# A change to a kernel

A Trainium2 kernel in raw Bass. Each change is traced through the code before it is run; then its result is given, and at the end why.

## The inputs

From the reference program:

~~~python
kernel_name = 'mk_adj_preln_d2_adj_r2_4ad4a1'
~~~

The reference program's inputs, by name, type and shape:

~~~text
x: float32 [16, 512, 384]
adj: float32 [16, 512, 512]
L0_gnn_Wl: float32 [2, 384, 384]
L0_gnn_bl: float32 [2, 384]
L0_gnn_Ws: float32 [2, 384, 384]
L0_gnn_bs: float32 [2, 384]
L0_gnn_Wr: float32 [2, 384, 384]
L0_gnn_br: float32 [2, 384]
L0_gnn_ln_w: float32 [2, 384]
L0_gnn_ln_b: float32 [2, 384]
L1_gnn_W_left: float32 [2, 384, 384]
L1_gnn_W_right: float32 [2, 384, 384]
L1_gnn_W_lin: float32 [2, 384, 384]
L1_gnn_b_lin: float32 [2, 384]
L1_gnn_ln_a: float32 [2, 384]
L1_gnn_ln_b: float32 [2, 384]
~~~

## The kernel

This version passes the check below. Parts that the changes do not touch are left out, as marked.

~~~python
from contextlib import ExitStack
import concourse.bass as bass
from concourse import mybir
ALU = mybir.AluOpType
ACT = mybir.ActivationFunctionType
AX_X = mybir.AxisListType.X
F32 = mybir.dt.float32
F32R = mybir.dt.float32r
P = 128
LAYERS = 4
NORM_EPS, ATT_EPS, SOFT_EPS, EXP_EPS = 1e-5, 1e-10, 1e-12, 1e-3
MIN_COLS = 256
def sections(last):
    out = []
    for l in range(LAYERS):
        out += [("E", 0, l)] + [("R", 1, 1)] * (l == 2) + [("F", 0, l)] + [("X", 1, 0)] * (l == 0)
        out += [("H", 0, l), ("T", 1, l), ("K", 0, l), ("E", 1, l)]
        out += [("R", 0, l)] * (l % 2) + [("F", 1, l)]
        ahead = l == LAYERS - 1
        out += [("X", 0, 0)] * (ahead and not last) + [("H", 1, l)]
        out += [("T", 0, (l + 1) % LAYERS)] * (not (ahead and last)) + [("K", 1, l)]
    return out + [("R", 1, 3)]
AHEAD = [("X", 0, 0), ("T", 0, 0)]
SOFT, EXPL, BOTH = (0, 1), (2, 3), (0, 1, 2, 3)
class Signal:
    def __init__(self, ctx, nc, name, keys, step=1, ahead=0):
        self.sem = ctx.enter_context(nc.semaphore(name))
        self.index = {k: n for n, k in enumerate(keys)}
        assert len(self.index) == len(keys)
        self.turn, self.step, self.ahead = len(keys), step, ahead
    def credit(self, eng):
        if self.turn > self.ahead:
            eng.sem_inc(self.sem, (self.turn - self.ahead) * self.step)
    def at(self, it, key, back=0):
        return (it + 1) * (self.turn * self.step) + (self.index[key] + 1 - back) * self.step
def program(nc, x, adj, adj_t, wl, bl, ws, bs, wr, br, ln_w, ln_b, w_left, w_right, w_lin, b_lin, ln_a, ln_b2, norm_t, out):
    G, S, D = x.shape
    NT, NC, PAIRS = S // P, D // P, G // 2
    DX = D + 2
    SCALE = float(D) ** -0.5
    LOOP, LAST = sections(False), sections(True)
    DIAG = NT
    def keys(section, layers, n, loop=LOOP):
        return [(b, l, i) for s, b, l in loop if s == section and l in layers for i in range(n)]
    def jobs_of(s, b, l):
        soft = l in SOFT
        if s == "T":
            return [("T", b, l, c) for c in range(NC)]
        if s == "E" and soft:
            return [("U", b, l, t) for t in range(NT)]
        if s == "E":
            return [("M", b, l, i) for i in range(2 * NC)]
        if s == "F" and soft:
            return [("V", b, l, i) for i in range(2 * NT)]
        if s == "F":
            return [("V", b, l, 0), ("V", b, l, 1)] + [(k, b, l, t) for t in range(NT) for k in ("UL", "UR")]
        if s == "H" and soft:
            return [("HS", b, l, t) for t in range(NT)]
        if s == "H":
            return [("V", b, l, 2), ("V", b, l, 3)]
        if s == "K":
            return [("D", b, l, i) for i in range(NT + 1) if soft] + [("C", b, l, t) for t in range(NT)]
        return []
    jobs = [j for s in LOOP for j in jobs_of(*s)]
    bank_of = {j: n % 8 for n, j in enumerate(jobs)}
    def occupants(order):
        held, before = {}, {}
        for turn in (0, 1):
            for j in [j for s in (LOOP if turn == 0 else order) for j in jobs_of(*s)]:
                before[j] = held.get(bank_of[j])
                held[bank_of[j]] = (j, turn)
        return {j: (k[0], 1 - k[1]) for j, k in before.items() if k}
    V_KEYS = [(b, l, i) for k, b, l, i in jobs if k == "V"]
    with ExitStack() as ctx:
        def sb(name, shape, dt=F32):
            return ctx.enter_context(nc.sbuf_tensor(name, shape, dt))
        def signal(name, k, step=1, ahead=0):
            return Signal(ctx, nc, name, k, step, ahead)
        bank = [ctx.enter_context(nc.psum_tensor(f"bank{i}", [P, 512], F32)) for i in range(8)]
        xs = [sb(f"x{b}", [P, NT, D]) for b in range(2)]
        adjs = [sb(f"adj{b}", [P, NT, S]) for b in range(2)]
        adjt = [sb(f"adjT{b}", [P, NT, S]) for b in range(2)]
        hthi = [sb(f"hThi{b}", [P, NC, S], F32R) for b in range(2)]
        htlo = [sb(f"hTlo{b}", [P, NC, S], F32R) for b in range(2)]
        HRING = 2
# ... lines 86 to 90 left out
        athi = sb("attThi", [P, NT + 1, S], F32R)
        atlo = sb("attTlo", [P, NT + 1, S], F32R)
# ... lines 93 to 99 left out
        RING = 2
# ... lines 101 to 105 left out
        gb = sb("gb", [P, 2, D])
# ... lines 107 to 124 left out
        gb_in = signal("gb_in", [1, 3], 32)
        gbt_in = ctx.enter_context(nc.semaphore("gbT_in"))
        stored = [signal(f"stored{b}", ["o"], 16) for b in range(2)]
        full = {k: signal("full_" + k, [(b, l, i) for kk, b, l, i in jobs if kk == k], 1, NC * (k == "T"))
                for k in ("T", "U", "M", "V", "HS", "D", "C", "UL", "UR")}
        masks_done = ctx.enter_context(nc.semaphore("masks_done"))
        mask_step = ctx.enter_context(nc.semaphore("mask_step"))
        const_done = ctx.enter_context(nc.semaphore("const_done"))
        relu_done = signal("relu_done", keys("T", BOTH, NC), 1, NC)
# ... lines 134 to 137 left out
        exp_done = signal("exp_done", keys("F", BOTH, NT))
# ... lines 139 to 143 left out
        rec_done = signal("rec_done", keys("F", SOFT, 1))
        rec2_done = signal("rec2_done", keys("F", SOFT, 1))
        biased_done = signal("biased_done", V_KEYS)
        vhi_done = signal("vhi_done", V_KEYS)
        vlo_done = signal("vlo_done", V_KEYS)
        hs_done = signal("hs_done", keys("H", SOFT, NT))
        dhi_done = signal("dhi_done", keys("K", SOFT, NT + 1))
        dlo_done = signal("dlo_done", keys("K", SOFT, NT + 1))
        mhi_done = signal("mhi_done", keys("E", EXPL, 2 * NC))
        mlo_done = signal("mlo_done", keys("E", EXPL, 2 * NC))
        adjr_done = signal("adjR_done", keys("F", (2,), 1))
        adjl_done = signal("adjL_done", keys("F", EXPL, 1))
        adjl2_done = signal("adjL2_done", keys("F", EXPL, 1))
        right_done = signal("right_done", keys("F", EXPL, NT))
        left_done = signal("left_done", keys("F", EXPL, NT))
        scores_done = signal("scores_done", keys("F", EXPL, NT))
        weighted_done = signal("weighted_done", keys("F", EXPL, NT))
        ahi_done = signal("ahi_done", keys("F", EXPL, NT))
        alo_done = signal("alo_done", keys("F", EXPL, NT))
        rsum_done = signal("rsum_done", keys("K", EXPL, NT))
        rrec_done = signal("rrec_done", keys("K", EXPL, NT))
        ctx_done = signal("ctx_done", keys("K", SOFT, NT))
        ectx_done = signal("ectx_done", keys("K", EXPL, NT))
# ... lines 167 to 170 left out
        root_done = signal("root_done", keys("K", BOTH, 1))
# ... lines 172 to 174 left out
        norm_done = signal("norm_done", keys("K", BOTH, NT))
        gain_done = signal("gain_done", keys("R", BOTH, NT))
        affine_done = signal("affine_done", keys("R", BOTH, NT))
        resid_done = signal("resid_done", keys("R", BOTH, NT))
# ... lines 179 to 183 left out
        xroot_done = signal("xroot_done", x_one, 1, 1)
# ... lines 185 to 187 left out
        wlo_done = [signal(f"wlo_done{s}", [1, 2, 3, 0], 1, 1) for s in range(3)]
        empties = {"T": relu_done, "U": exp_done, "M": mlo_done, "V": biased_done, "HS": hs_done,
                   "D": dlo_done, "UL": left_done, "UR": right_done}
        def w_turn(it, l):
            return it - (l == 0)
        def h_turn(it, b, l):
            return it - ((b, l) == (0, 0))
        def turns(eng, run, own):
            for s in own:
                s.credit(eng)
            for s in AHEAD:
                run(*s, -1, None)
            with eng.Fori(0, PAIRS - 1) as it:
                for s in LOOP:
                    run(*s, it, False)
            for s in LAST:
                run(*s, PAIRS - 1, True)
        block = ctx.enter_context(nc.Block())
        @block.sync
        def _(sp):
            w_dram = lambda s, l: ((wl, wr, ws) if l < 2 else (w_left, w_right, w_lin))[s][l % 2].rearrange("(c p) o -> p c o", p=P)
            b_dram = lambda s, l: ((bl, br, bs) if l < 2 else (None, None, b_lin))[s][l % 2:l % 2 + 1, :].partition_broadcast(P)
            def load_w(s, l, it):
                sp.dma_start(wraw[:, s], w_dram(s, l)).then_inc(w_in[s].sem, 16)
            def load_bias(s, l):
                sp.dma_start(bias[:, s, :], b_dram(s, l)).then_inc(bias_in[s].sem, 16)
            def load_x(b, pair):
                sp.dma_start(xs[b][:, :, :], x[pair * 2 + b].rearrange("(t p) d -> p t d", p=P)).then_inc(x_in[b].sem, 16)
            def load_adj(b, pair):
                sp.dma_start(adjs[b][:, :, :], adj[pair * 2 + b].rearrange("(t p) s -> p t s", p=P)).then_inc(adj_in[b].sem, 16)
            def load_adjt(b, pair):
                sp.dma_start(adjt[b][:, :, :], adj_t[pair * 2 + b].rearrange("(t p) s -> p t s", p=P)).then_inc(adjt_in[b].sem, 16)
# ... lines 220 to 231 left out
            def run(s, b, l, it, last):
                nxt = (l + 1) % LAYERS
                if s == "E" and b == 0 and l in (0, 2):
                    prev = it - (l == 0)
                    sp.wait_ge(affine_done.sem, affine_done.at(prev, (1, 3 if l == 0 else 1, NT - 1)))
                    g_, b_ = (ln_w, ln_b) if l == 0 else (ln_a, ln_b2)
                    sp.dma_start(gb[:, 0, :], g_[1:2, :].partition_broadcast(P)).then_inc(gb_in.sem, 16)
                    sp.dma_start(gb[:, 1, :], b_[1:2, :].partition_broadcast(P)).then_inc(gb_in.sem, 16)
                if s == "F" and b == 0:
                    for w in range(3):
                        sp.wait_ge(whi_done[w].sem, whi_done[w].at(w_turn(it, l), l))
                        sp.wait_ge(wlo_done[w].sem, wlo_done[w].at(w_turn(it, l), l))
                        load_w(w, nxt, it)
                if s == "H" and b == 1:
                    if l in SOFT:
                        sp.wait_ge(hs_done.sem, hs_done.at(it, (1, l, NT - 1)))
                    else:
                        sp.wait_ge(biased_done.sem, biased_done.at(it, (1, l, NT - 1)))
                    for w in range(3):
                        if w == 2 or nxt in SOFT:
                            load_bias(w, nxt)
                if s == "H" and l == LAYERS - 1 and not last:
                    sp.wait_ge(right_done.sem, right_done.at(it, (b, l, NT - 1)))
                    load_adj(b, it + 1)
                    sp.wait_ge(left_done.sem, left_done.at(it, (b, l, NT - 1)))
                    sp.wait_ge(weighted_done.sem, weighted_done.at(it, (b, l, NT - 1)))
                    load_adjt(b, it + 1)
                if s == "R" and l == LAYERS - 1:
                    sp.wait_ge(resid_done.sem, resid_done.at(it, (b, l, NT - 1)))
                    sp.dma_start(out[it * 2 + b].rearrange("(t p) d -> p t d", p=P), xs[b][:, :, :]).then_inc(stored[b].sem, 16)
                    sp.wait_ge(stored[b].sem, stored[b].at(it, "o"))
                    if not last:
                        load_x(b, it + 1)
            with sp.Fori(0, PAIRS - 1) as it:
                for s in LOOP:
                    run(*s, it, False)
            for s in LAST:
                run(*s, PAIRS - 1, True)
        @block.tensor
        def _(pe):
            before = {False: occupants(LOOP), True: occupants(LAST)}
            def open_bank(job, it, last):
                if last is not None:
                    (k, b, l, i), turn = before[last][job]
                    s = empties[k] if k != "C" else ctx_done if l in SOFT else ectx_done
                    if not (k == "M" and job[0] in ("UL", "UR")):
                        pe.wait_ge(s.sem, s.at(it - turn, (b, l, i)))
                return bank[bank_of[job]]
            def split_product(dst, terms):
                total = 3 * len(terms)
                k = 0
                for shi, slo, rhi, rlo in terms:
                    for a, c in ((shi, rhi), (shi, rlo), (slo, rhi)):
                        ins = pe.matmul(dst, a, c, start=(k == 0), stop=(k == total - 1))
                        k += 1
                return ins
            def wait_h(b, l, it):
                pe.wait_ge(hthi_done.sem, hthi_done.at(h_turn(it, b, l), (b, l, NC - 1)))
                pe.wait_ge(htlo_done.sem, htlo_done.at(h_turn(it, b, l), (b, l, NC - 1)))
            def wait_w(s, l, it):
                pe.wait_ge(whi_done[s].sem, whi_done[s].at(w_turn(it, l), l))
                pe.wait_ge(wlo_done[s].sem, wlo_done[s].at(w_turn(it, l), l))
            def rows_times_w(job, b, t, s, it, last):
                dst = open_bank(job, it, last)
                cols = slice(t * P, (t + 1) * P)
                split_product(dst[:, 0:D], [(hthi[b][:, c, cols], htlo[b][:, c, cols], whi[:, s, c, :], wlo[:, s, c, :])
                                            for c in range(NC)]).then_inc(full[job[0]].sem, 1)
# ... lines 299 to 310 left out
                        ins.then_inc(full["T"].sem, 1)
# ... lines 312 to 327 left out
                                                  for c in range(NC)]).then_inc(full["M"].sem, 1)
# ... lines 329 to 358 left out
                        ins.then_inc(full["D"].sem, 1)
# ... lines 360 to 369 left out
                                                    for a, v in pairs]).then_inc(full["C"].sem, 1)
# ... lines 371 to 379 left out
                                                     for j in range(NT)]).then_inc(full["C"].sem, 1)
# ... lines 381 to 383 left out
        def source_of(kind, b, l, i):
            return bank[bank_of[(kind, b, l, i)]]
        @block.scalar
        def _(act):
            def split_w(s, l, it):
                act.wait_ge(w_in[s].sem, w_in[s].at(it, l))
                act.activation(whi[:, s], wraw[:, s], ACT.Copy).then_inc(whi_done[s].sem, 1)
            def value_hi(b, l, i, it):
                dst = vhi[:, i, :] if l in SOFT else linhi[:, i, 0:D]
                act.wait_ge(biased_done.sem, biased_done.at(it, (b, l, i)))
                act.activation(dst, biased[:, biased_done.index[(b, l, i)] % RING, :], ACT.Copy).then_inc(vhi_done.sem, 1)
            def att_hi(b, l, t, it):
                act.wait_ge(weighted_done.sem, weighted_done.at(it, (b, l, t)))
                act.activation(athi[:, t, :], e[:, t, :], ACT.Copy).then_inc(ahi_done.sem, 1)
            def run(s, b, l, it, last):
                soft = l in SOFT
                if s == "X" or (s, l) == ("R", 1):
                    ph = 0 if s == "X" else 1
                    act.wait_ge(xoff_done.sem, xoff_done.at(it, (b, ph)))
                    if s == "X":
                        pt = (0, 0) if b == 1 else (1, 3)
                        if last is not None:
                            act.wait_ge(relu_done.sem, relu_done.at(h_turn(it, *pt), (*pt, NC - 1)))
                            act.wait_ge(resid_done.sem, resid_done.at(it - b, (b, 3, NT - 1)))
                    for t in range(NT):
                        act.activation(n[:, t, :], xs[b][:, t, :], ACT.Identity, bias=xvec["off"][:, b, ph, t:t + 1],
                                       scale=xvec["root"][:, b, ph, t:t + 1]).then_inc(xnorm_done.sem, 1)
                if s == "T":
                    for c in range(NC):
                        act.wait_ge(full["T"].sem, full["T"].at(it, (b, l, c)))
                        act.wait_ge(hthi_done.sem, hthi_done.at(it, (b, l, c), HRING))
                        act.wait_ge(htlo_done.sem, htlo_done.at(it, (b, l, c), HRING))
                        if l % 2:
                            g = l // 2
                            act.activation(htf[:, relu_done.index[(b, l, c)] % HRING, :], source_of("T", b, l, c)[:, :], ACT.Relu, bias=gbt[:, g, 1, c:c + 1],
                                           scale=gbt[:, g, 0, c:c + 1]).then_inc(relu_done.sem, 1)
                        else:
                            act.activation(htf[:, relu_done.index[(b, l, c)] % HRING, :], source_of("T", b, l, c)[:, :], ACT.Relu).then_inc(relu_done.sem, 1)
                if s == "E" and not soft:
                    for i in range(2 * NC):
                        act.wait_ge(full["M"].sem, full["M"].at(it, (b, l, i)))
                        act.activation(mhi[:, i, :], source_of("M", b, l, i)[:, :], ACT.Copy).then_inc(mhi_done.sem, 1)
                if s == "E" and soft:
                    for t in range(NT):
                        act.wait_ge(nmax_done.sem, nmax_done.at(it, (b, l, t)))
                        if t == 0:
                            act.wait_ge(diag_done.sem, diag_done.at(it, (b, l, 0), 1))
                            act.wait_ge(alo_done.sem, alo_done.at(it - 1, (1, 3, NT - 1)))
                        act.activation(e[:, t, :], source_of("U", b, l, t)[:, :], ACT.Exp, bias=vecs["nmax"][:, b, l, t:t + 1],
                                       scale=SCALE, accum_out=vecs["esum"][:, b, l, t:t + 1]).then_inc(exp_done.sem, 1)
                if s == "F" and soft:
                    for i in range(2 * NT):
                        value_hi(b, l, i, it)
                if s == "F" and not soft:
                    value_hi(b, l, 0, it)
                    value_hi(b, l, 1, it)
                    for t in range(NT):
                        act.wait_ge(scores_done.sem, scores_done.at(it, (b, l, t)))
                        act.activation(e[:, t, :], e[:, t, :], ACT.Exp, scale=SCALE).then_inc(exp_done.sem, 1)
                        if t > 0:
                            att_hi(b, l, t - 1, it)
                if s == "H" and b == 1:
                    k, i = ("V", 2 * NT - 1) if soft else ("M", 2 * NC - 1)
                    act.wait_ge(full[k].sem, full[k].at(it, (b, l, i)))
                    split_w(0, (l + 1) % LAYERS, it)
                    split_w(1, (l + 1) % LAYERS, it)
                if s == "H" and not soft:
                    att_hi(b, l, NT - 1, it)
                    value_hi(b, l, 2, it)
                    value_hi(b, l, 3, it)
                if s == "K":
                    if b == 1:
                        k, i = ("HS", NT - 1) if soft else ("V", NT - 1)
                        act.wait_ge(full[k].sem, full[k].at(it, (b, l, i)))
                        split_w(2, (l + 1) % LAYERS, it)
                    if soft:
                        for i in range(NT + 1):
                            act.wait_ge(full["D"].sem, full["D"].at(it, (b, l, i)))
                            act.activation(athi[:, i, :], source_of("D", b, l, i)[:, :], ACT.Copy).then_inc(dhi_done.sem, 1)
                    else:
                        for t in range(NT):
                            act.wait_ge(rrec_done.sem, rrec_done.at(it, (b, l, t)))
                            act.activation(n[:, t, :], source_of("C", b, l, t)[:, 0:D], ACT.Copy,
                                           scale=vecs["rec"][:, b, l, t:t + 1]).then_inc(ectx_done.sem, 1)
                    act.wait_ge(off_done.sem, off_done.at(it, (b, l, 0)))
                    for t in range(NT):
                        act.activation(n[:, t, :], n[:, t, :], ACT.Identity, bias=vecs["off"][:, b, l, t:t + 1],
                                       scale=vecs["rs"][:, b, l, t:t + 1]).then_inc(norm_done.sem, 1)
            for s in range(3):
                split_w(s, 0, -1)
# ... lines 474 to 476 left out
        def _(dve):
            def add_bias(b, l, i, it):
                slot = i // NT if l in SOFT else 2
                dve.wait_ge(full["V"].sem, full["V"].at(it, (b, l, i)))
                if i % NT == 0:
                    dve.wait_ge(bias_in[slot].sem, bias_in[slot].at(w_turn(it, l), l))
                dve.wait_ge(vhi_done.sem, vhi_done.at(it, (b, l, i), RING))
                dve.wait_ge(vlo_done.sem, vlo_done.at(it, (b, l, i), RING))
                dve.tensor_tensor(biased[:, biased_done.index[(b, l, i)] % RING, :], source_of("V", b, l, i)[:, 0:D],
                                  bias[:, slot, :], ALU.add).then_inc(biased_done.sem, 1)
            def att_lo(b, l, t, it):
                dve.wait_ge(ahi_done.sem, ahi_done.at(it, (b, l, t)))
                dve.tensor_tensor(atlo[:, t, :], e[:, t, :], athi[:, t, :].bitcast(F32), ALU.subtract).then_inc(alo_done.sem, 1)
            def norm_x(b, ph, it):
                for t in range(NT):
                    dve.bn_stats(stats[:, t, :], xs[b][:, t, :]).then_inc(xstats_done.sem, 1)
                dve.wait_ge(xstats_done.sem, xstats_done.at(it, (b, ph, NT - 1)))
                dve.tensor_copy(carrier[:, :], stats[:, NT - 1, 0:1])
                for t in range(NT):
                    dve.bn_aggr(xmv[:, b, ph, t, :], stats[:, t, :]).then_inc(xaggr_done.sem, 1)
                dve.wait_ge(xaggr_done.sem, xaggr_done.at(it, (b, ph, NT - 1)))
                dve.tensor_scalar(xvec["va"][:, b, ph, :], xmv[:, b, ph, :, 1], NORM_EPS, None, ALU.add).then_inc(xva_done.sem, 1)
                dve.wait_ge(xroot_done.sem, xroot_done.at(it, (b, ph)))
                dve.scalar_tensor_tensor(out=xvec["off"][:, b, ph, :], in0=xmv[:, b, ph, :, 0], scalar=-1.0,
                                         in1=xvec["root"][:, b, ph, :], op0=ALU.mult, op1=ALU.mult).then_inc(xoff_done.sem, 1)
            def run(s, b, l, it, last):
                soft = l in SOFT
# ... lines 504 to 520 left out
                        dve.tensor_tensor(mlo[:, i, :], source_of("M", b, l, i)[:, :], mhi[:, i, :].bitcast(F32),
                                          ALU.subtract).then_inc(mlo_done.sem, 1)
                if s == "F" and soft:
                    if l == 0:
                        dve.wait_ge(adj_in[b].sem, adj_in[b].at(it - 1, "a"))
                    for i in range(2 * NT):
# ... lines 527 to 531 left out
                        else:
# ... lines 533 to 535 left out
                            dve.tensor_tensor_reduce(diag_scratch[:, :], e[:, t, t * P:(t + 1) * P], ident[:, :], 1.0, 0.0,
                                                     ALU.mult, ALU.add, v["diag"][:, t:t + 1]).then_inc(diag_done.sem, 1)
                    dve.scalar_tensor_tensor(out=v["den"], in0=v["esum"], scalar=ATT_EPS, in1=v["dsum"],
                                             op0=ALU.mult, op1=ALU.add).then_inc(den_done.sem, 1)
                    dve.wait_ge(den_done.sem, den_done.at(it, (b, l, 0)))
                    dve.reciprocal(v["rec"], v["den"]).then_inc(rec_done.sem, 1)
                    dve.wait_ge(rec_done.sem, rec_done.at(it, (b, l, 0)))
                    dve.tensor_tensor(v["rec2"], v["rec"], v["rec"], ALU.mult).then_inc(rec2_done.sem, 1)
                if s == "F" and not soft:
                    add_bias(b, l, 0, it)
                    add_bias(b, l, 1, it)
                    if l == 2:
                        dve.wait_ge(adjr_done.sem, adjr_done.at(it, (b, l, 0)))
                    dve.wait_ge(adjl2_done.sem, adjl2_done.at(it, (b, l, 0)))
                    for t in range(NT):
                        lo = t * P
                        dve.wait_ge(full["UL"].sem, full["UL"].at(it, (b, l, t)))
                        if t == 0:
                            dve.wait_ge(ahi_done.sem, ahi_done.at(it, (b, l, 0), 1))
                        if t > 0:
                            dve.tensor_tensor(e[:, t, 0:lo], source_of("UL", b, l, t)[:, 0:lo], adjt[b][:, t, 0:lo], ALU.mult)
                        dve.tensor_tensor(lower[:, t, :], source_of("UL", b, l, t)[:, lo:lo + P], upper[:, t, :],
                                          ALU.mult).then_inc(left_done.sem, 1)
                        dve.wait_ge(full["UR"].sem, full["UR"].at(it, (b, l, t)))
                        dve.tensor_tensor(e[:, t, lo:S], source_of("UR", b, l, t)[:, lo:S], adjs[b][:, t, lo:S],
                                          ALU.mult).then_inc(right_done.sem, 1)
                        if t >= 2:
                            att_lo(b, l, t - 2, it)
                if s == "H" and soft:
                    dve.wait_ge(bias_in[2].sem, bias_in[2].at(w_turn(it, l), l))
                    for t in range(NT):
                        dve.wait_ge(full["HS"].sem, full["HS"].at(it, (b, l, t)))
                        dve.tensor_tensor(hs[:, t, :], source_of("HS", b, l, t)[:, 0:D], bias[:, 2, :], ALU.add).then_inc(hs_done.sem, 1)
                if s == "H" and not soft:
                    att_lo(b, l, NT - 2, it)
                    add_bias(b, l, 2, it)
                    att_lo(b, l, NT - 1, it)
                    add_bias(b, l, 3, it)
                if s == "K":
                    if soft:
                        for i in range(NT + 1):
                            dve.wait_ge(dhi_done.sem, dhi_done.at(it, (b, l, i)))
                            dve.tensor_tensor(atlo[:, i, :], source_of("D", b, l, i)[:, :], athi[:, i, :].bitcast(F32),
                                              ALU.subtract).then_inc(dlo_done.sem, 1)
                        dve.wait_ge(hs_done.sem, hs_done.at(it, (b, l, NT - 1)))
                        dve.wait_ge(diag_done.sem, diag_done.at(it, (b, l, NT - 1)))
                    for t in range(NT):
                        dve.wait_ge(full["C"].sem, full["C"].at(it, (b, l, t)))
                        if soft:
                            dve.scalar_tensor_tensor(out=n[:, t, :], in0=hs[:, t, :], scalar=v["diag"][:, t:t + 1],
                                                     in1=source_of("C", b, l, t)[:, 0:D], op0=ALU.mult, op1=ALU.add).then_inc(ctx_done.sem, 1)
                            dve.wait_ge(ctx_done.sem, ctx_done.at(it, (b, l, t)))
                        else:
                            dve.tensor_scalar(v["den"][:, t:t + 1], source_of("C", b, l, t)[:, D:D + 1], ATT_EPS, None,
                                              ALU.add).then_inc(rsum_done.sem, 1)
                            dve.wait_ge(rsum_done.sem, rsum_done.at(it, (b, l, t)))
                            dve.reciprocal(v["rec"][:, t:t + 1], v["den"][:, t:t + 1]).then_inc(rrec_done.sem, 1)
                            dve.wait_ge(ectx_done.sem, ectx_done.at(it, (b, l, t)))
                        dve.bn_stats(stats[:, t, :], n[:, t, :]).then_inc(stats_done.sem, 1)
# ... lines 595 to 600 left out
                    if soft:
                        dve.tensor_tensor(v["va"], var, v["rec2"], ALU.mult).then_inc(va_done.sem, 1)
                        dve.wait_ge(va_done.sem, va_done.at(it, (b, l, 0)))
                        dve.tensor_scalar(v["vb"], v["va"], SOFT_EPS, None, ALU.add).then_inc(vb_done.sem, 1)
                        dve.wait_ge(root_done.sem, root_done.at(it, (b, l, 0)))
                        dve.tensor_tensor(v["rs"], v["root"], v["rec"], ALU.mult).then_inc(rs_done.sem, 1)
                    else:
                        dve.tensor_scalar(v["va"], var, float(D) / (D - 1), None, ALU.mult).then_inc(va_done.sem, 1)
                        dve.wait_ge(root_done.sem, root_done.at(it, (b, l, 0)))
                        dve.tensor_scalar(v["vb"], v["root"], EXP_EPS, None, ALU.add).then_inc(eps_done.sem, 1)
                        dve.wait_ge(eps_done.sem, eps_done.at(it, (b, l, 0)))
                        dve.reciprocal(v["rs"], v["vb"]).then_inc(rs_done.sem, 1)
                    dve.wait_ge(rs_done.sem, rs_done.at(it, (b, l, 0)))
                    dve.scalar_tensor_tensor(out=v["off"], in0=mean, scalar=-1.0, in1=v["rs"],
                                             op0=ALU.mult, op1=ALU.mult).then_inc(off_done.sem, 1)
                if s == "R":
                    for t in range(NT):
                        dve.wait_ge(affine_done.sem, affine_done.at(it, (b, l, t)))
                        dve.scalar_tensor_tensor(out=xs[b][:, t, :], in0=n[:, t, :], scalar=0.0, in1=xs[b][:, t, :],
                                                 op0=ALU.max, op1=ALU.add).then_inc(resid_done.sem, 1)
                    if l == 1:
                        dve.wait_ge(resid_done.sem, resid_done.at(it, (b, l, NT - 1)))
                        norm_x(b, 1, it)
            dve.memset(half[:, 0, :], 0.5).then_inc(const_done, 1)
            dve.memset(half[:, 1, :], -0.5).then_inc(const_done, 1)
            dve.memset(linhi[:, :, D:DX].bitcast(F32), 1.0).then_inc(const_done, 1)
            dve.memset(linlo[:, :, D:DX].bitcast(F32), 0.0).then_inc(const_done, 1)
            dve.wait_ge(masks_done, 3)
            turns(dve, run, [hthi_done, max_done, nmax_done, masked_done, diag_done, den_done, rec_done, rec2_done, biased_done,
                             hs_done, dlo_done, mlo_done, right_done, left_done, alo_done, rsum_done, rrec_done, ctx_done,
                             stats_done, aggr_done, va_done, vb_done, eps_done, rs_done, off_done, resid_done,
                             xstats_done, xaggr_done, xva_done, xoff_done])
        @block.gpsimd
        def _(pool):
            def split_w(s, l, it):
                pool.wait_ge(whi_done[s].sem, whi_done[s].at(it, l))
                pool.tensor_tensor(wlo[:, s], wraw[:, s], whi[:, s].bitcast(F32), ALU.subtract).then_inc(wlo_done[s].sem, 1)
            def value_lo(b, l, i, it):
                hi, dst = (vhi[:, i, :], vlo[:, i, :]) if l in SOFT else (linhi[:, i, 0:D], linlo[:, i, 0:D])
                pool.wait_ge(vhi_done.sem, vhi_done.at(it, (b, l, i)))
                pool.tensor_tensor(dst, biased[:, biased_done.index[(b, l, i)] % RING, :], hi.bitcast(F32),
                                   ALU.subtract).then_inc(vlo_done.sem, 1)
            def diagonal(a):
                v = a[:, :, :].rearrange("p t s -> p (t s)")
                return [v[:, t * (S + P):t * (S + P) + P] for t in range(NT)]
            def weigh(b, l, t, it):
                pool.wait_ge(exp_done.sem, exp_done.at(it, (b, l, t)))
                pool.tensor_tensor(e[:, t, :], e[:, t, :], adjt[b][:, t, :], ALU.mult).then_inc(weighted_done.sem, 1)
            def run(s, b, l, it, last):
                soft = l in SOFT
                if s == "T":
                    for c in range(NC):
                        pool.wait_ge(hthi_done.sem, hthi_done.at(it, (b, l, c)))
                        pool.tensor_tensor(htlo[b][:, c, :], htf[:, relu_done.index[(b, l, c)] % HRING, :], hthi[b][:, c, :].bitcast(F32),
                                           ALU.subtract).then_inc(htlo_done.sem, 1)
                if s == "F" and soft:
                    for i in range(NT):
# ... lines 658 to 665 left out
                if s == "F" and not soft:
                    if l == 2:
# ... lines 668 to 671 left out
                        pool.wait_ge(adjt_in[b].sem, adjt_in[b].at(it - 1, "a"))
                    pool.wait_ge(left_done.sem, left_done.at(it, (b, l, 0), 1))
                    if l == 2 and b == 0:
                        pool.wait_ge(full["D"].sem, full["D"].at(it, (1, 1, NT)))
                    for t, blk in enumerate(diagonal(adjt[b])):
                        ins = pool.tensor_tensor(upper[:, t, :], blk, m_up[:, :], ALU.mult)
                    ins.then_inc(adjl_done.sem, 1)
                    pool.wait_ge(adjl_done.sem, adjl_done.at(it, (b, l, 0)))
                    for t, blk in enumerate(diagonal(adjt[b])):
                        ins = pool.tensor_tensor(upper[:, t, :], blk, upper[:, t, :], ALU.subtract)
                    ins.then_inc(adjl2_done.sem, 1)
                    value_lo(b, l, 0, it)
                    value_lo(b, l, 1, it)
                    for t in range(NT):
                        blk = diagonal(e)[t]
                        pool.wait_ge(right_done.sem, right_done.at(it, (b, l, t)))
                        pool.tensor_tensor(blk, blk, lower[:, t, :], ALU.add).then_inc(scores_done.sem, 1)
                        if t > 0:
                            weigh(b, l, t - 1, it)
                if s == "H" and b == 1:
                    split_w(0, (l + 1) % LAYERS, it)
                    split_w(1, (l + 1) % LAYERS, it)
                if s == "H" and not soft:
                    weigh(b, l, NT - 1, it)
                    value_lo(b, l, 2, it)
                    value_lo(b, l, 3, it)
                if s == "K":
                    if b == 1:
                        split_w(2, (l + 1) % LAYERS, it)
                    src = vb_done if soft else va_done
                    pool.wait_ge(src.sem, src.at(it, (b, l, 0)))
                    pool.tensor_tensor(vecs["root"][:, b, l, :], vecs["vb" if soft else "va"][:, b, l, :],
                                       half[:, 1 if soft else 0, :], ALU.pow).then_inc(root_done.sem, 1)
                if s == "R":
                    pool.wait_ge(gb_in.sem, gb_in.at(it, l))
                    for t in range(NT):
                        pool.wait_ge(norm_done.sem, norm_done.at(it, (b, l, t)))
                        pool.tensor_tensor(n[:, t, :], n[:, t, :], gb[:, 0, :], ALU.mult).then_inc(gain_done.sem, 1)
                        pool.wait_ge(gain_done.sem, gain_done.at(it, (b, l, t)))
                        pool.tensor_tensor(n[:, t, :], n[:, t, :], gb[:, 1, :], ALU.add).then_inc(affine_done.sem, 1)
                if s == "X" or (s, l) == ("R", 1):
                    ph = 0 if s == "X" else 1
                    pool.wait_ge(xva_done.sem, xva_done.at(it, (b, ph)))
                    pool.tensor_tensor(xvec["root"][:, b, ph, :], xvec["va"][:, b, ph, :], half[:, 1, :],
                                       ALU.pow).then_inc(xroot_done.sem, 1)
            for m in (ident, m_up, m_lo):
                pool.memset(m[:, :], 1.0).then_inc(mask_step, 1)
# ... lines 719 to 721 left out
                                   pattern=[[sign, P]], channel_multiplier=-sign).then_inc(masks_done, 1)
            pool.wait_ge(masks_done, 3)
            pool.wait_ge(const_done, 4)
            for s in range(3):
                split_w(s, 0, -1)
            turns(pool, run, [htlo_done, upper_done, lower_done, vlo_done, adjr_done, adjl_done, adjl2_done, scores_done,
                              weighted_done, root_done, gain_done, affine_done, xroot_done, *wlo_done])
_NAMES = ["L0_gnn_Wl", "L0_gnn_bl", "L0_gnn_Ws", "L0_gnn_bs", "L0_gnn_Wr", "L0_gnn_br", "L0_gnn_ln_w", "L0_gnn_ln_b",
          "L1_gnn_W_left", "L1_gnn_W_right", "L1_gnn_W_lin", "L1_gnn_b_lin", "L1_gnn_ln_a", "L1_gnn_ln_b"]
def kernel(**inputs):
    import numpy as _np
    import concourse.bacc as _bacc
    from concourse import mybir as _mybir
    from concourse.bass_utils import run_bass_kernel_spmd as _run
    nc = _bacc.Bacc("TRN2", target_bir_lowering=False, num_devices=1)
    arrays, args = {}, []
    def give(name, a):
        a = _np.ascontiguousarray(a)
        arrays[f"in_{name}_dram"] = a
        args.append(nc.dram_tensor(f"in_{name}_dram", a.shape, _mybir.dt.from_np(a.dtype), kind="ExternalInput").ap())
    x = _np.asarray(inputs["x"])
    adj = _np.asarray(inputs["adj"])
    give("x", x)
    give("adj", adj)
    give("adj_t", adj.transpose(0, 2, 1))
    for name in _NAMES:
        a = _np.asarray(inputs[name])
        give(name, a.transpose(0, 2, 1) if a.ndim == 3 else a)
    norms = _np.stack([_np.asarray(inputs[k])[0] for k in ("L0_gnn_ln_w", "L0_gnn_ln_b", "L1_gnn_ln_a", "L1_gnn_ln_b")])
    give("norm_t", norms.reshape(2, 2, -1, P).transpose(3, 0, 1, 2))
    out = nc.dram_tensor("out_0_dram", x.shape, _mybir.dt.float32, kind="ExternalOutput").ap()
    program(nc, *args, out)
    r = _run(nc, [arrays], core_ids=[0])
    return r.results[0]["out_0_dram"]
~~~

## The check

Each version is built for the chip and then run in the instruction-level simulator with its race detector on. The run must end, and the outputs must be finite and agree with the reference within bounds. A version can fail by a data race, a semaphore race, a deadlock, NaN or inf, wrong values, a read of memory that it has not written, or a refusal by the build. The simulator fills memory that was never written with NaN and refuses most reads of bytes that still belong to an earlier tile.

## Change 1, to the kernel above

~~~diff
--- before.py
+++ after.py
@@ -14,10 +14,10 @@
     out = []
     for l in range(LAYERS):
         out += [("E", 0, l)] + [("R", 1, 1)] * (l == 2) + [("F", 0, l)] + [("X", 1, 0)] * (l == 0)
-        out += [("H", 0, l), ("T", 1, l), ("K", 0, l), ("E", 1, l)]
-        out += [("R", 0, l)] * (l % 2) + [("F", 1, l)]
+        out += [("H", 0, l), ("D", 0, l), ("T", 1, l), ("K", 0, l), ("E", 1, l)]
         ahead = l == LAYERS - 1
-        out += [("X", 0, 0)] * (ahead and not last) + [("H", 1, l)]
+        out += [("R", 0, l)] * (l % 2) + [("X", 0, 0)] * (ahead and not last)
+        out += [("F", 1, l), ("H", 1, l), ("D", 1, l)]
         out += [("T", 0, (l + 1) % LAYERS)] * (not (ahead and last)) + [("K", 1, l)]
     return out + [("R", 1, 3)]
 AHEAD = [("X", 0, 0), ("T", 0, 0)]
@@ -53,13 +53,15 @@
         if s == "F" and soft:
             return [("V", b, l, i) for i in range(2 * NT)]
         if s == "F":
-            return [("V", b, l, 0), ("V", b, l, 1)] + [(k, b, l, t) for t in range(NT) for k in ("UL", "UR")]
+            return [("V", b, l, 0)] + [(k, b, l, t) for t in range(NT) for k in ("UL", "UR")]
         if s == "H" and soft:
             return [("HS", b, l, t) for t in range(NT)]
         if s == "H":
-            return [("V", b, l, 2), ("V", b, l, 3)]
+            return [("V", b, l, t) for t in range(1, NT)]
+        if s == "D":
+            return [("D", b, l, i) for i in range(NT + 1) if soft]
         if s == "K":
-            return [("D", b, l, i) for i in range(NT + 1) if soft] + [("C", b, l, t) for t in range(NT)]
+            return [("C", b, l, t) for t in range(NT)]
         return []
     jobs = [j for s in LOOP for j in jobs_of(*s)]
     bank_of = {j: n % 8 for n, j in enumerate(jobs)}
@@ -147,8 +149,8 @@
         vhi_done = signal("vhi_done", V_KEYS)
         vlo_done = signal("vlo_done", V_KEYS)
         hs_done = signal("hs_done", keys("H", SOFT, NT))
-        dhi_done = signal("dhi_done", keys("K", SOFT, NT + 1))
-        dlo_done = signal("dlo_done", keys("K", SOFT, NT + 1))
+        dhi_done = signal("dhi_done", keys("D", SOFT, NT + 1))
+        dlo_done = signal("dlo_done", keys("D", SOFT, NT + 1))
         mhi_done = signal("mhi_done", keys("E", EXPL, 2 * NC))
         mlo_done = signal("mlo_done", keys("E", EXPL, 2 * NC))
         adjr_done = signal("adjR_done", keys("F", (2,), 1))
@@ -250,16 +252,14 @@
                     for w in range(3):
                         if w == 2 or nxt in SOFT:
                             load_bias(w, nxt)
-                if s == "H" and l == LAYERS - 1 and not last:
+                if s == "D" and l == LAYERS - 1 and not last:
                     sp.wait_ge(right_done.sem, right_done.at(it, (b, l, NT - 1)))
                     load_adj(b, it + 1)
-                    sp.wait_ge(left_done.sem, left_done.at(it, (b, l, NT - 1)))
                     sp.wait_ge(weighted_done.sem, weighted_done.at(it, (b, l, NT - 1)))
                     load_adjt(b, it + 1)
                 if s == "R" and l == LAYERS - 1:
                     sp.wait_ge(resid_done.sem, resid_done.at(it, (b, l, NT - 1)))
-                    sp.dma_start(out[it * 2 + b].rearrange("(t p) d -> p t d", p=P), xs[b][:, :, :]).then_inc(stored[b].sem, 16)
-                    sp.wait_ge(stored[b].sem, stored[b].at(it, "o"))
+                    sp.dma_start(out[it * 2 + b].rearrange("(t p) d -> p t d", p=P), n[:, :, :]).then_inc(stored[b].sem, 16)
                     if not last:
                         load_x(b, it + 1)
             with sp.Fori(0, PAIRS - 1) as it:
@@ -267,6 +267,8 @@
                     run(*s, it, False)
             for s in LAST:
                 run(*s, PAIRS - 1, True)
+            for b in range(2):
+                sp.wait_ge(stored[b].sem, stored[b].at(PAIRS - 1, "o"))
         @block.tensor
         def _(pe):
             before = {False: occupants(LOOP), True: occupants(LAST)}
@@ -401,10 +403,10 @@
                     ph = 0 if s == "X" else 1
                     act.wait_ge(xoff_done.sem, xoff_done.at(it, (b, ph)))
                     if s == "X":
-                        pt = (0, 0) if b == 1 else (1, 3)
+                        if last is not None and b == 1:
+                            act.wait_ge(relu_done.sem, relu_done.at(it - 1, (0, 0, NC - 1)))
                         if last is not None:
-                            act.wait_ge(relu_done.sem, relu_done.at(h_turn(it, *pt), (*pt, NC - 1)))
-                            act.wait_ge(resid_done.sem, resid_done.at(it - b, (b, 3, NT - 1)))
+                            act.wait_ge(stored[b].sem, stored[b].at(it - b, "o"))
                     for t in range(NT):
                         act.activation(n[:, t, :], xs[b][:, t, :], ACT.Identity, bias=xvec["off"][:, b, ph, t:t + 1],
                                        scale=xvec["root"][:, b, ph, t:t + 1]).then_inc(xnorm_done.sem, 1)
@@ -436,31 +438,28 @@
                         value_hi(b, l, i, it)
                 if s == "F" and not soft:
                     value_hi(b, l, 0, it)
-                    value_hi(b, l, 1, it)
                     for t in range(NT):
                         act.wait_ge(scores_done.sem, scores_done.at(it, (b, l, t)))
                         act.activation(e[:, t, :], e[:, t, :], ACT.Exp, scale=SCALE).then_inc(exp_done.sem, 1)
                         if t > 0:
                             att_hi(b, l, t - 1, it)
-                if s == "H" and b == 1:
-                    k, i = ("V", 2 * NT - 1) if soft else ("M", 2 * NC - 1)
-                    act.wait_ge(full[k].sem, full[k].at(it, (b, l, i)))
-                    split_w(0, (l + 1) % LAYERS, it)
-                    split_w(1, (l + 1) % LAYERS, it)
                 if s == "H" and not soft:
                     att_hi(b, l, NT - 1, it)
-                    value_hi(b, l, 2, it)
-                    value_hi(b, l, 3, it)
+                    for t in range(1, NT):
+                        value_hi(b, l, t, it)
+                if s == "D" and soft:
+                    for i in range(NT + 1):
+                        act.wait_ge(full["D"].sem, full["D"].at(it, (b, l, i)))
+                        act.activation(athi[:, i, :], source_of("D", b, l, i)[:, :], ACT.Copy).then_inc(dhi_done.sem, 1)
                 if s == "K":
                     if b == 1:
                         k, i = ("HS", NT - 1) if soft else ("V", NT - 1)
                         act.wait_ge(full[k].sem, full[k].at(it, (b, l, i)))
-                        split_w(2, (l + 1) % LAYERS, it)
-                    if soft:
-                        for i in range(NT + 1):
-                            act.wait_ge(full["D"].sem, full["D"].at(it, (b, l, i)))
-                            act.activation(athi[:, i, :], source_of("D", b, l, i)[:, :], ACT.Copy).then_inc(dhi_done.sem, 1)
-                    else:
+                        for w in range(3):
+                            split_w(w, (l + 1) % LAYERS, it)
+                    if last and (b, l) == (1, 3):
+                        act.wait_ge(stored[0].sem, stored[0].at(it, "o"))
+                    if not soft:
                         for t in range(NT):
                             act.wait_ge(rrec_done.sem, rrec_done.at(it, (b, l, t)))
                             act.activation(n[:, t, :], source_of("C", b, l, t)[:, 0:D], ACT.Copy,
@@ -487,6 +486,9 @@
             def att_lo(b, l, t, it):
                 dve.wait_ge(ahi_done.sem, ahi_done.at(it, (b, l, t)))
                 dve.tensor_tensor(atlo[:, t, :], e[:, t, :], athi[:, t, :].bitcast(F32), ALU.subtract).then_inc(alo_done.sem, 1)
+            def weigh(b, l, t, it):
+                dve.wait_ge(exp_done.sem, exp_done.at(it, (b, l, t)))
+                dve.tensor_tensor(e[:, t, :], e[:, t, :], adjt[b][:, t, :], ALU.mult).then_inc(weighted_done.sem, 1)
             def norm_x(b, ph, it):
                 for t in range(NT):
                     dve.bn_stats(stats[:, t, :], xs[b][:, t, :]).then_inc(xstats_done.sem, 1)
@@ -543,7 +545,6 @@
                     dve.tensor_tensor(v["rec2"], v["rec"], v["rec"], ALU.mult).then_inc(rec2_done.sem, 1)
                 if s == "F" and not soft:
                     add_bias(b, l, 0, it)
-                    add_bias(b, l, 1, it)
                     if l == 2:
                         dve.wait_ge(adjr_done.sem, adjr_done.at(it, (b, l, 0)))
                     dve.wait_ge(adjl2_done.sem, adjl2_done.at(it, (b, l, 0)))
@@ -559,6 +560,8 @@
                         dve.wait_ge(full["UR"].sem, full["UR"].at(it, (b, l, t)))
                         dve.tensor_tensor(e[:, t, lo:S], source_of("UR", b, l, t)[:, lo:S], adjs[b][:, t, lo:S],
                                           ALU.mult).then_inc(right_done.sem, 1)
+                        if t >= 1:
+                            weigh(b, l, t - 1, it)
                         if t >= 2:
                             att_lo(b, l, t - 2, it)
                 if s == "H" and soft:
@@ -568,15 +571,18 @@
                         dve.tensor_tensor(hs[:, t, :], source_of("HS", b, l, t)[:, 0:D], bias[:, 2, :], ALU.add).then_inc(hs_done.sem, 1)
                 if s == "H" and not soft:
                     att_lo(b, l, NT - 2, it)
+                    weigh(b, l, NT - 1, it)
+                    add_bias(b, l, 1, it)
+                    att_lo(b, l, NT - 1, it)
                     add_bias(b, l, 2, it)
-                    att_lo(b, l, NT - 1, it)
                     add_bias(b, l, 3, it)
+                if s == "D" and soft:
+                    for i in range(NT + 1):
+                        dve.wait_ge(dhi_done.sem, dhi_done.at(it, (b, l, i)))
+                        dve.tensor_tensor(atlo[:, i, :], source_of("D", b, l, i)[:, :], athi[:, i, :].bitcast(F32),
+                                          ALU.subtract).then_inc(dlo_done.sem, 1)
                 if s == "K":
                     if soft:
-                        for i in range(NT + 1):
-                            dve.wait_ge(dhi_done.sem, dhi_done.at(it, (b, l, i)))
-                            dve.tensor_tensor(atlo[:, i, :], source_of("D", b, l, i)[:, :], athi[:, i, :].bitcast(F32),
-                                              ALU.subtract).then_inc(dlo_done.sem, 1)
                         dve.wait_ge(hs_done.sem, hs_done.at(it, (b, l, NT - 1)))
                         dve.wait_ge(diag_done.sem, diag_done.at(it, (b, l, NT - 1)))
                     for t in range(NT):
@@ -614,9 +620,14 @@
                     dve.scalar_tensor_tensor(out=v["off"], in0=mean, scalar=-1.0, in1=v["rs"],
                                              op0=ALU.mult, op1=ALU.mult).then_inc(off_done.sem, 1)
                 if s == "R":
+                    dve.wait_ge(gb_in.sem, gb_in.at(it, l))
+                    for t in range(NT):
+                        dve.wait_ge(norm_done.sem, norm_done.at(it, (b, l, t)))
+                        dve.tensor_tensor(n[:, t, :], n[:, t, :], gb[:, 0, :], ALU.mult).then_inc(gain_done.sem, 1)
                     for t in range(NT):
                         dve.wait_ge(affine_done.sem, affine_done.at(it, (b, l, t)))
-                        dve.scalar_tensor_tensor(out=xs[b][:, t, :], in0=n[:, t, :], scalar=0.0, in1=xs[b][:, t, :],
+                        dst = xs[b] if l == 1 else n
+                        dve.scalar_tensor_tensor(out=dst[:, t, :], in0=n[:, t, :], scalar=0.0, in1=xs[b][:, t, :],
                                                  op0=ALU.max, op1=ALU.add).then_inc(resid_done.sem, 1)
                     if l == 1:
                         dve.wait_ge(resid_done.sem, resid_done.at(it, (b, l, NT - 1)))
@@ -627,7 +638,7 @@
             dve.memset(linlo[:, :, D:DX].bitcast(F32), 0.0).then_inc(const_done, 1)
             dve.wait_ge(masks_done, 3)
             turns(dve, run, [hthi_done, max_done, nmax_done, masked_done, diag_done, den_done, rec_done, rec2_done, biased_done,
-                             hs_done, dlo_done, mlo_done, right_done, left_done, alo_done, rsum_done, rrec_done, ctx_done,
+                             hs_done, dlo_done, mlo_done, right_done, left_done, weighted_done, gain_done, alo_done, rsum_done, rrec_done, ctx_done,
                              stats_done, aggr_done, va_done, vb_done, eps_done, rs_done, off_done, resid_done,
                              xstats_done, xaggr_done, xva_done, xoff_done])
         @block.gpsimd
@@ -643,9 +654,6 @@
             def diagonal(a):
                 v = a[:, :, :].rearrange("p t s -> p (t s)")
                 return [v[:, t * (S + P):t * (S + P) + P] for t in range(NT)]
-            def weigh(b, l, t, it):
-                pool.wait_ge(exp_done.sem, exp_done.at(it, (b, l, t)))
-                pool.tensor_tensor(e[:, t, :], e[:, t, :], adjt[b][:, t, :], ALU.mult).then_inc(weighted_done.sem, 1)
             def run(s, b, l, it, last):
                 soft = l in SOFT
                 if s == "T":
@@ -681,32 +689,26 @@
                         ins = pool.tensor_tensor(upper[:, t, :], blk, upper[:, t, :], ALU.subtract)
                     ins.then_inc(adjl2_done.sem, 1)
                     value_lo(b, l, 0, it)
-                    value_lo(b, l, 1, it)
                     for t in range(NT):
                         blk = diagonal(e)[t]
                         pool.wait_ge(right_done.sem, right_done.at(it, (b, l, t)))
                         pool.tensor_tensor(blk, blk, lower[:, t, :], ALU.add).then_inc(scores_done.sem, 1)
-                        if t > 0:
-                            weigh(b, l, t - 1, it)
-                if s == "H" and b == 1:
-                    split_w(0, (l + 1) % LAYERS, it)
-                    split_w(1, (l + 1) % LAYERS, it)
                 if s == "H" and not soft:
-                    weigh(b, l, NT - 1, it)
-                    value_lo(b, l, 2, it)
-                    value_lo(b, l, 3, it)
+                    for t in range(1, NT):
+                        value_lo(b, l, t, it)
                 if s == "K":
                     if b == 1:
-                        split_w(2, (l + 1) % LAYERS, it)
+                        split_w(0, (l + 1) % LAYERS, it)
+                        split_w(1, (l + 1) % LAYERS, it)
                     src = vb_done if soft else va_done
                     pool.wait_ge(src.sem, src.at(it, (b, l, 0)))
                     pool.tensor_tensor(vecs["root"][:, b, l, :], vecs["vb" if soft else "va"][:, b, l, :],
                                        half[:, 1 if soft else 0, :], ALU.pow).then_inc(root_done.sem, 1)
+                    if b == 1:
+                        split_w(2, (l + 1) % LAYERS, it)
                 if s == "R":
                     pool.wait_ge(gb_in.sem, gb_in.at(it, l))
                     for t in range(NT):
-                        pool.wait_ge(norm_done.sem, norm_done.at(it, (b, l, t)))
-                        pool.tensor_tensor(n[:, t, :], n[:, t, :], gb[:, 0, :], ALU.mult).then_inc(gain_done.sem, 1)
                         pool.wait_ge(gain_done.sem, gain_done.at(it, (b, l, t)))
                         pool.tensor_tensor(n[:, t, :], n[:, t, :], gb[:, 1, :], ALU.add).then_inc(affine_done.sem, 1)
                 if s == "X" or (s, l) == ("R", 1):
@@ -725,7 +727,7 @@
             for s in range(3):
                 split_w(s, 0, -1)
             turns(pool, run, [htlo_done, upper_done, lower_done, vlo_done, adjr_done, adjl_done, adjl2_done, scores_done,
-                              weighted_done, root_done, gain_done, affine_done, xroot_done, *wlo_done])
+                              root_done, affine_done, xroot_done, *wlo_done])
 _NAMES = ["L0_gnn_Wl", "L0_gnn_bl", "L0_gnn_Ws", "L0_gnn_bs", "L0_gnn_Wr", "L0_gnn_br", "L0_gnn_ln_w", "L0_gnn_ln_b",
           "L1_gnn_W_left", "L1_gnn_W_right", "L1_gnn_W_lin", "L1_gnn_b_lin", "L1_gnn_ln_a", "L1_gnn_ln_b"]
 def kernel(**inputs):
~~~

### Trace

1. Hunks in order.
- `sections`: new section "D" after each H; X(0,0) moves ahead of F(1,3).
- `jobs_of`: V1 moves from F to H on explicit layers, and D jobs leave K. Bank numbers shift.
- `dhi_done`, `dlo_done` are keyed by "D".
- sync: the adjacency reloads run in D and the `left_done` wait goes. The output is stored from `n`, the wait on `stored` goes, and final waits are added.
- scalar: X waits on `stored`; weight splits all sit in K; D has its own section; K(1,3) of the last pair waits for `stored[0]`.
- vector: gains `weigh` and the gain multiply; resid for l=3 writes `n`; V1 moves to H.
- gpsimd: loses `weigh` and gain; the w2 split follows root.
- Credits for `weighted_done` and `gain_done` move to vector.

2. Order for l=3 is E03, F03, H03, D03, T13, K03, E13, R03, X00, F13, H13, D13, T00, K13, then R13. The last pair omits X00 and T00.

3. Tensor engine body: its `run` is partly left out and no hunk touches it. Whether it dispatches through `jobs_of` or by section name is not visible, and it must follow the new V1 and D placement. The remaining steps take the job order of `jobs_of`.

4. Banks, soft layer, HS0 at base 0 (four row tiles, two column tiles, from the eight V jobs and 512-column banks). D0..D4 take 4..8, T takes 9 and 10, C takes 11..14. Predecessors: D0..D3 follow V4..V7, D4 follows HS0, T follows HS1 and HS2, C0 follows HS3, C1..C3 follow D0..D2. Vector empties HS in H and D in D, both before it needs C. `occupants` is computed from the same lists, so each wait names the new predecessor. No cycle.

5. Banks, explicit layer, M0..M3 at 0..3. V0 is 4, UL0 5, UR0 6, UL1 7, UR1 8, UL2 9, UR2 10, UL3 11, UR3 12, V1..V3 13..15. The exemption `k == "M" and job[0] in ("UL", "UR")` now covers UR1, UL2, UR2 and UL3. Could UR1 overwrite M0 before `mlo_done`? UL0 and UR0 consume the M-derived operands and come earlier on the tensor queue, where matmuls complete in program order; their wait is in the unseen part. The old exempt jobs UL1..UR2 were also after UR0, so the need is the same. UR3 waits for V0's `biased_done`, the first vector act in F. V1 waits for `left_done` of UL0. Both can be met.

6. Does weigh on vector make a cycle? At t=1 vector does right(1), then weigh(0), which needs exp(0), which needs scores(0) from right(0). At t=2: right(2), weigh(1) needs exp(1); att_lo(0) needs ahi(0), issued by scalar after exp(1) and needing weighted(0), already done. At t=3: weigh(2) needs exp(2), att_lo(1) needs ahi(1), met by weigh(1). In H: att_lo(2) needs ahi(2), issued after exp(3), which needs right(3); then weigh(3), add_bias(1), att_lo(3), add_bias(2), add_bias(3). Scalar does att_hi(3), then values 1, 2, 3. Biased ring 2: add_bias(3) waits for vhi and vlo of V1, and scalar and gpsimd issue those without needing V3. No cycle.

7. Same-engine read after write: weigh writes `e[:, t]` on vector and att_lo reads it on vector. The Trainium skill, on the Vector engine, says issue order does not make this safe. Here att_lo waits for `ahi_done`, and scalar raised that after waiting for `weighted_done`. Ordered by `act.wait_ge(weighted_done.sem, ...)`.

8. Is dropping `left_done` before `load_adjt` a hole? Vector's read `adjt[b][:, t, 0:lo]` has no semaphore and precedes left, right and weigh on the same in-order engine. weighted(3) needs exp(3), scores(3) and right(3), and `scores_done` follows left via right. The gpsimd readers of `adjt` finished before `adjl2_done`, for which vector waited. `weighted_done` covers all of them.

9. Output from `n`. The store of R(0,3) waits for `resid_done`. The next writer of `n` is scalar's X(0,0), waiting `stored[0].at(it)`: pair 0 gives 1*16 + 16 = 32, credit 16 plus one DMA. The credit line is unseen, but the old wait for 32 after one DMA needs it. In the last pair the next writer is K(1,3), guarded by the `last` wait. For b=1 the next writer is X(1,0) of the next trip: `stored[1].at(it - 1)` is 16 at it=0, the credit, and 32 at it=1. K(0,0) on vector writes `n` only after T(1,0), whose relu follows X(1,0) on scalar.

10. `load_x` no longer waits for the store. Nothing conflicts: the store reads `n`, while vector's last read of `xs[b]` is counted in `resid_done`. Two stores of one b are never in flight together, since X (or the final wait) lies between, so a wait on `stored` has one possible increment. The end waits keep the run open for the last two DMAs.

11. X no longer waits for relu(1,3). T(1,3) reads `n`; scalar waits `full["T"]` in its own T(1,3), then runs K(0,3) before X(0,0). For b=1 the relu wait is kept with the same value, it-1. The l=3 resid is covered through `stored`.

12. X(0,0) before F(1,3): vector waits for `x_in[0]`, whose load sync issues in R(0,3) after resid(0,3), already past on vector. Before it, sync needs right(0,3) and weighted(0,3), both earlier. gpsimd does root for X right after R(0,3). `stats` stays on vector and K(0,3) is finished with it. No loop of waits appears.

13. Gain on vector: it waits for `gb_in` and `norm_done`, gpsimd waits `gain_done`, resid waits `affine_done`. The reload of `gb` waits for affine(1,·,3), which implies every gain read of `gb[:, 0]`. The l=3 resid is elementwise in place over `n`, with identical input and output patterns. l=1 still updates `xs`, which norm_x and the second residual read.

14. athi/atlo in D: scalar waits `full["D"]`, which the tensor engine raises after the previous C products in its order; atlo follows through `dhi_done`. E(1,l) overwrites `e` after scalar has passed all five D waits. Keys of `dhi_done` run in the order all engines follow.

15. Weight splits: `full` HS3 or V3 is the last product with this layer's weights, so writing whi 0..2 after it is safe, and wlo follows whi. Scalar issues all three splits before waiting on rrec or off, so gpsimd's w0 and w1 ahead of root cannot block. Next-layer loads wait for both signals.

16. Credits: `weighted_done` and `gain_done` are left in one list only, that of the engine which now increments them. Operands moved to vector are SBUF fp32, legal there.

17. Weighing: no printed line gives a fault. The riskiest new access is the store reading `n` while later phases rewrite it, closed by `act.wait_ge(stored[b].sem, stored[b].at(it - b, "o"))` and the K(1,3) wait. The remaining doubt is the unseen tensor body: if it does V1 inside F, its bank wait on UL0 would deadlock. The forecast is a pass.

Verdict before the run: it passes the check (chance of passing: 80 in 100).

### Result

The version passed the check.

## Why change 1 passed

A near version failed with a data race:

~~~text
RaceCondition: Single-core race (core 0)
WRITE(n) without proper synchronization with prior op READ(n) that updates stored0 to 144, but this WRITE only waited on stored0 >= 128. The prior op is SDMA packets on HWDGE queue of SP (qSPDynamicHW) engines 0,1,2,3,4,5,6,7,8,9,10,11,12,13,14,15 (#258 on engine 0).
Prior Instruction I-264 :  SP DMACopy wait:S[resid_done]>=140 out=[dt.float32@out_0_dram_set+2752512:[[384, 128], [49152, 4], [1, 384]]] in=[dt.float32@n_set:[[1536, 128], [384, 4], [1, 384]]] queue=qSPDynamicHW mode=Copy oob_is_err=True cce_op=AluOpType.bypass single_packet=False ant_dge_precooked=True  update:S[stored0]+=16
[cut]
~~~

From that version to this one:

~~~diff
--- before.py
+++ after.py
@@ -458,4 +458,6 @@
                         for w in range(3):
                             split_w(w, (l + 1) % LAYERS, it)
+                    if last and (b, l) == (1, 3):
+                        act.wait_ge(stored[0].sem, stored[0].at(it, "o"))
                     if not soft:
                         for t in range(NT):
~~~

The output is now stored from `n`, a buffer both batches share, and sync no longer waits straight after the store. Every next write of `n` must therefore wait for that DMA. In the loop, scalar's X(0,0) does so with `act.wait_ge(stored[b].sem, stored[b].at(it - b, "o"))`. `LAST` omits X(0,0), so for the last pair only the two lines under `if last and (b, l) == (1, 3):` stand between store 0 and K(1,3), whose scalar activation writes `n`.

The near version lacks exactly those lines. Its message fits: output offset 2752512 is 14 · 196608, so it = 7, b = 0, and `resid_done` 140 is 8·16 + 12. `stored[0].at(7, "o")` is 8·16 + 16 = 144. The highest value scalar had waited for was 128, the it = 6 value from X(0,0). The message names the read but not the writer; it is likely the K(1,3) activation.

The rule comes from the message, and the Trainium skill's DMA page agrees: the full completion count orders a DMA against later accesses. Store 1 is covered by X(1,0) with `stored[1].at(it - 1, "o")`, and by the final waits. Before the change, the store read `xs[b]` and sync waited for it before `load_x`.

On a chip. No chip run of this version is shown, and a pass in the simulator leaves that open.

The trace in hindsight. Step 9 decided it: it found the last-pair writer and its guard. False: step 4, "two column tiles"; the message's 384 columns give NC = 3. So "T takes 9 and 10" is 9 to 11, "C takes 11..14" is 12 to 15, T follows HS1 to HS3, and C0 to C3 follow D0 to D3. Step 5, "M0..M3 at 0..3": M is 0..5, V0 6, UL0 7, UR0 8, UR3 14, V1..V3 15..17; exempt now are UR0 to UL3, formerly UL0 to UR2. UR0 is itself exempt now, and UL0 and UR0 were before, so step 5's argument that every exempt job comes after UR0 falls; now only UL0 precedes them all. Its UR3-after-V0 and V1-after-UL0 waits survive. Steps 3, 5 and 14 rested on the left-out tensor body, 9 on an unseen credit, 12 on an unseen `x_in` wait. The pass settles the V1 deadlock doubt in the simulator.

To carry over. When a DMA's source moves to a shared buffer and its immediate wait is dropped, find the next writer of that buffer in each peeled or shortened trip, and check that it waits for that trip's full completion count.
